# A change to a kernel

A Trainium2 kernel in Tile for eight cores. Each change is traced through the code before it is run; then its result is given, and at the end why.

## The inputs

From the reference program:

~~~python
kernel_name = 'mk_flamingo_gated_d1_seqx_r2_c3399b'
~~~

The reference program's inputs, by name, type and shape, before any split over the cores:

~~~text
x: bfloat16 [4, 1024, 1024]
ctx_2048: bfloat16 [4, 1024, 1024]
g_xattn: bfloat16 [1]
g_ffn: bfloat16 [1]
L0_xattn_Wq: bfloat16 [1024, 1024]
L0_xattn_bq: bfloat16 [1024]
L0_xattn_Wk: bfloat16 [1024, 1024]
L0_xattn_bk: bfloat16 [1024]
L0_xattn_Wv: bfloat16 [1024, 1024]
L0_xattn_bv: bfloat16 [1024]
L0_xattn_Wo: bfloat16 [1024, 1024]
L0_xattn_bo: bfloat16 [1024]
L0_ffn_w_gate: bfloat16 [1024, 64]
L0_ffn_w_shared_up: bfloat16 [1024, 512]
L0_ffn_w_shared_down: bfloat16 [256, 1024]
L0_ffn_w_up: bfloat16 [64, 1024, 256]
L0_ffn_w_down: bfloat16 [64, 128, 1024]
~~~

## The kernel

This version passes the check below.

~~~python
from contextlib import ExitStack
import numpy as np
import ml_dtypes
import concourse.tile as tile
from concourse import mybir, bass
from concourse.libnrt import PhysicalAddress, get_dma_mask_from_physical, logical_to_physical_core_id
from concourse.kernels.custom_comms.operand import DstId, remote_transfer
GROUPS = [list(range(8))]
F16 = mybir.dt.float16
BF = mybir.dt.bfloat16
F32 = mybir.dt.float32
I32 = mybir.dt.int32
U32 = mybir.dt.uint32
ACT = mybir.ActivationFunctionType
ALU = mybir.AluOpType
AX = mybir.AxisListType
CAP = 512.0
NX = 2
def input_shard_spec():
    s = (None, ("core_b", "hbm"), None)
    w = (("core_a", "core_b", "hbm"), None)
    e = (("core_b", "hbm"), None, None)
    return {"x": s, "ctx_2048": s, "L0_xattn_Wq": w, "L0_xattn_Wk": w, "L0_xattn_Wv": w, "L0_xattn_Wo": w,
            "L0_ffn_w_up": e, "L0_ffn_w_down": e}
def sends(tc, cc, sem, items):
    for arm in tc.SwitchCoreId([mybir.EngineType.Pool], n=128):
        r = arm.logical % 8
        base = arm.logical - r
        ps = arm.pa.phys
        for dst_rank, src, dst in items(r):
            pd = logical_to_physical_core_id(base + dst_rank, arm.node_id_4, trn_type="TRN2")
            pa = PhysicalAddress.from_phys(pd)
            m = get_dma_mask_from_physical(ps, pd)
            cc.remote_dma_fused([remote_transfer(dst_ids=[DstId(rid=pa.rid, pnc=pa.pnc)], dma_engine_mask=m,
                                                 remote_sem=sem.sem, src=src, dst=dst)])
def kernel(tc, ins, outs):
    nc = tc.nc
    nc.allow_low_precision(reason="fp16 activations").__enter__()
    nc.allow_non_contiguous_dma(reason="small").__enter__()
    V, S, G, P = nc.vector, nc.scalar, nc.gpsimd, nc.tensor
    out = outs[0]
    pid = nc.partition_id()
    SQ = nc.sync
    f16 = np.float16
    eye = np.eye(128, dtype=np.float32)
    c16 = np.zeros((128, 128 + 128 + 128 + 16 + 8 * 128 + 8 + 128), f16)
    c16[:, 0:128] = eye
    c16[:, 128:256] = np.triu(np.ones((128, 128)), 1)
    c16[:, 256:384] = 1.0
    c16[:, 384:400] = np.arange(16)[None]
    pp_, lo_ = np.arange(128)[:, None], np.arange(128)[None]
    for a in range(8):
        c16[:, 400 + a * 128:400 + (a + 1) * 128] = ((lo_ // 16 == a) & (lo_ % 16 == pp_ // 8))
    c16[:, 1424:1432] = (np.arange(8)[None] == pp_ % 8)
    for rq in range(4):
        for b in range(2):
            c16[:, 1432 + (rq * 2 + b) * 16:1432 + (rq * 2 + b) * 16 + 16] = (rq * 256 + pp_ * 2 + b + 1)
    t_io = nc.inline_tensor(np.broadcast_to(np.repeat(np.arange(16), 128)[None], (128, 2048)).astype(f16), name="t_io")
    t_c16 = nc.inline_tensor(c16, name="t_c16")
    t_idbf = nc.inline_tensor(eye.astype(ml_dtypes.bfloat16), name="t_idbf")
    cf = (1025 + np.arange(128, dtype=np.float32))[:, None].copy()
    t_cf = nc.inline_tensor(cf, name="t_cf")
    qm = np.zeros((8, 64, 8, 16), f16)
    km = np.zeros((9, 64, 8, 16), f16)
    for j in range(8):
        qm[j, :, j, :] = 60000.0
        km[j] = -60000.0
        km[j, :, j, :] = 0.0
    km[8] = 64.0
    t_qm = nc.inline_tensor(qm.reshape(8, 64, 128), name="t_qm")
    t_km = nc.inline_tensor(km.reshape(9, 64, 128), name="t_km")
    fl = np.zeros((8, 2), np.float32)
    fl[4:, 0] = 1.0
    fl[:4, 1] = 1.0
    t_fl = nc.inline_tensor(fl, name="t_fl")
    vd = nc.dram_tensor("vd", [512, 1024], F16)
    rec = [nc.dram_tensor(f"rec{h}", [8, 256, 1024], BF) for h in range(2)]
    xD = [nc.dram_tensor(f"xD{h}", [1024, 1024], F16) for h in range(2)]
    partD = [nc.dram_tensor(f"partD{h}", [3, 128, 2048], F16) for h in range(2)]
    acc = [nc.dram_tensor(f"acc{h}", [1024 + 128, 1024], F16) for h in range(2)]
    st = ExitStack()
    with st:
        cst = st.enter_context(tc.sbuf_pool(name="cst", bufs=1))
        ps = st.enter_context(tc.psum_pool(name="ps", bufs=1))
        stg = cst.tile([128, 8192], F16, name="stg")
        big = cst.tile([128, 4 * 8192], BF, name="big")
        mine = [cst.tile([128, 8, 32], F32, name=f"mine{h}") for h in range(2)]
        RTs = [cst.tile([128, 8, 2, 16], F32, name=f"RTs{h}") for h in range(2)]
        idbf = cst.tile([128, 128], BF, name="idbf")
        SQ.dma_start(out=idbf[:], in_=t_idbf[:])
        k16 = cst.tile([128, 1560], F16, name="k16")
        id16, tri, ones, iota = k16[:, 0:128], k16[:, 128:256], k16[:, 256:384], k16[:, 384:400]
        selA = k16[:, 400:1424].rearrange("p (a l) -> p a l", a=8)
        diag = k16[:, 1424:1432]
        tkr = k16[:, 1432:1560]
        kf = cst.tile([128, 1], F32, name="kf")
        def mm():
            return ps.tile([128, 512], F32, name="pm", tag="mm", bufs=2)
        ev = [0]
        def evac(o, i):
            ev[0] += 1
            if ev[0] % 2:
                V.tensor_copy(o, i)
            else:
                S.copy(o, i)
        rt = st.enter_context(tc.sbuf_pool(name="rt", bufs=1))
        x2 = [cst.tile([128, 2, 1024], F32, name=f"x2{h}") for h in range(2)]
        xn2T = [cst.tile([128, 8, 256], F16, name=f"xn2T{h}") for h in range(2)]
        with tc.collective(replica_groups=GROUPS, shared_outs=[big[:]] + [m[:] for m in mine] + [t[:] for t in partD] +
                           [t[:] for t in xD] + [t[:] for t in rec], sems=16) as cc:
            sm_w, sm_rt, sm_x, sm_p, sm_o = cc.sems[0:4], cc.sems[4:6], cc.sems[6:8], cc.sems[8:10], cc.sems[10:12]
            pa = ExitStack()
            qkv = pa.enter_context(tc.sbuf_pool(name="qkv", bufs=1, reuse_waits="tile"))
            pj = pa.enter_context(tc.sbuf_pool(name="pj", bufs=1, reuse_waits="tile"))
            V2 = qkv.tile([128, 64, 128], F16, name="V2")
            Qa = qkv.tile([128, 64, 128], F16, name="Qa")
            Ka = qkv.tile([128, 64, 128], F16, name="Ka")
            V2f, Qaf, Kaf = [t[:].rearrange("p r m -> p (r m)").bitcast(BF) for t in (V2, Qa, Ka)]
            wns = [Qaf[:, i * 1024:(i + 1) * 1024] for i in range(4)]
            wown = [Qaf[:, (4 + i) * 1024:(5 + i) * 1024] for i in range(4)]
            xn2 = [pj.tile([128, 2, 1024], F16, name=f"xn2{h}") for h in range(2)]
            ct = [stg[:, 0:2048].bitcast(BF).rearrange("p (b c) -> p b c", b=2), xn2[0][:].bitcast(BF)]
            xt = [stg[:, 2048:4096].bitcast(BF).rearrange("p (b c) -> p b c", b=2), xn2[1][:].bitcast(BF)]
            cT = [stg[:, 4096 + h * 2048:6144 + h * 2048].bitcast(BF).rearrange("p (c t) -> p c t", c=8) for h in range(2)]
            xgb = [stg[:, i * 1024:(i + 1) * 1024] for i in range(2)]
            yb = [stg[:, (2 + i) * 1024:(3 + i) * 1024] for i in range(2)]
            xgTb = [stg[:, (4 + i) * 1024:(5 + i) * 1024].rearrange("p (c t) -> p c t", c=8) for i in range(2)]
            bvo = pj.tile([128, 2, 1024], BF, name="bvo")
            bvb, bob = bvo[:, 0], bvo[:, 1]
            nat = pj.tile([128, 2, 1024], F16, name="nat")
            natn = [0]
            def natb():
                natn[0] += 1
                return nat[:, natn[0] % 2]
            wsu = [nat[:].rearrange("p b c -> p (b c)").bitcast(BF).rearrange("p (c e) -> p c e", c=4),
                   bvo[:].rearrange("p b c -> p (b c)").rearrange("p (c e) -> p c e", c=4)]
            wsdf = stg[:, 6144:8192].bitcast(BF)
            wsd = wsdf.rearrange("p (c e) -> p c e", c=2)
            wx = [(wsu[0].rearrange("p c e -> p (c e)"), bvb), (wsdf, bob)]
            qn = pid // 4
            def load_in(t, name, h):
                SQ.dma_start(out=t, in_=ins[name][bass.ds(qn + 2 * h, 1)].rearrange("n (p b) c -> p (n b) c", b=2))
            names = ("L0_xattn_Wk", "L0_xattn_Wv", "L0_xattn_Wq", "L0_xattn_Wo")
            SQ.dma_start(out=wns[0], in_=ins[names[0]][:])
            load_in(ct[0], "ctx_2048", 0)
            for i in range(1, 4):
                SQ.dma_start(out=wns[i], in_=ins[names[i]][:])
            load_in(xt[0], "x", 0)
            SQ.dma_start(out=k16[:], in_=t_c16[:])
            for i in range(4):
                tt = ps.tile([128, 8, 128], BF, name="tt", tag="tr", bufs=2)
                for c in range(8):
                    P.transpose(tt[:, c], wns[i][:, c * 128:c * 128 + 128], idbf[:])
                V.tensor_copy(wown[i], tt[:].rearrange("p c o -> p (c o)"))
                dst = big[:, i * 8192:(i + 1) * 8192].rearrange("p (r f) -> p r f", r=8)
                cc.remote_dma_broadcast_einops(dst, wown[i], remote_sem=sm_w[i], repeat="R p f -> S p R f")
                cc.wait_inc(sm_w[i], 16, acquire=[dst])
            wv = [big[:, i * 8192:(i + 1) * 8192].rearrange("p (o c m) -> p o c m", o=8, c=8) for i in range(4)]
            bqk = cst.tile([16, 128], BF, name="bqk")
            SQ.dma_start(out=bqk[0:8], in_=ins["L0_xattn_bq"][:].rearrange("(o p) -> o p", p=128))
            SQ.dma_start(out=bqk[8:16], in_=ins["L0_xattn_bk"][:].rearrange("(o p) -> o p", p=128))
            gtmp = cst.tile([128, 2], BF, name="gtmp")
            SQ.dma_start(out=gtmp[:, 0:1], in_=ins["g_xattn"][:].unsqueeze(0).to_broadcast([128, 1]))
            SQ.dma_start(out=gtmp[:, 1:2], in_=ins["g_ffn"][:].unsqueeze(0).to_broadcast([128, 1]))
            SQ.dma_start(out=bvb, in_=ins["L0_xattn_bv"][:].unsqueeze(0).to_broadcast([128, 1024]))
            SQ.dma_start(out=Ka[64:73], in_=t_km[:])
            for i in range(2):
                SQ.dma_start(out=Qa[64:72, i * 32:i * 32 + 32], in_=t_qm[:, i * 32:i * 32 + 32])
            SQ.dma_start(out=bob, in_=ins["L0_xattn_bo"][:].unsqueeze(0).to_broadcast([128, 1024]))
            G.memset(V2[:, :, 64:128], 1.0)
            tg = cst.tile([128, 2], F32, name="tg")
            S.preload_act_table_set("natural_log_exp_and_others")
            S.activation(tg[:], gtmp[:], ACT.Exp, scale=2.0)
            V.tensor_scalar(tg[:], tg[:], 1.0, None, op0=ALU.add)
            V.reciprocal(tg[:], tg[:])
            V.tensor_scalar(tg[:], tg[:], -2.0, 1.0, op0=ALU.mult, op1=ALU.add)
            bp = ps.tile([128, 16], BF, name="bp", tag="tr", bufs=2)
            P.transpose(bp[:], bqk[:], idbf[0:16, 0:16])
            bqkf = cst.tile([128, 2, 8], F32, name="bqkf")
            V.tensor_copy(bqkf[:].rearrange("p a o -> p (a o)"), bp[:])
            def layernorm(xin, xout, pool):
                stt = pool.tile([128, 2, 6], F32, name="stt", tag="stt", bufs=2)
                mv = pool.tile([128, 2], F32, name="mv", tag="mv", bufs=2)
                for h in range(2):
                    V.bn_stats(stt[:, h], xin[:, h * 512:h * 512 + 512])
                V.bn_aggr(mv[:], stt[:])
                rs = pool.tile([128, 1], F32, name="rs", tag="rs", bufs=2)
                V.tensor_scalar(rs[:], mv[:, 1:2], 1e-5, None, op0=ALU.add)
                S.activation(rs[:], rs[:], ACT.Ln)
                S.activation(rs[:], rs[:], ACT.Exp, scale=-0.5)
                V.tensor_scalar(xout, xin, mv[:, 0:1], rs[:], op0=ALU.subtract, op1=ALU.mult)
            xT = [None, None]
            def prep(h):
                for b in range(2):
                    t2 = ps.tile([128, 8, 128], BF, name="t2", tag="tr", bufs=2)
                    for c in range(8):
                        P.transpose(t2[:, c], ct[h][:, b, c * 128:c * 128 + 128], idbf[:])
                    evac(cT[h][:, :, b * 128:b * 128 + 128], t2[:])
                xT[h] = pj.tile([128, 8, 256], F16, name="xTh", tag="xaT", bufs=2)
                for b in range(2):
                    xn = natb()
                    layernorm(xt[h][:, b], xn, pj)
                    t1 = ps.tile([128, 8, 128], F16, name="t1", tag="tr", bufs=2)
                    for c in range(8):
                        P.transpose(t1[:, c], xn[:, c * 128:c * 128 + 128], id16)
                    evac(xT[h][:, :, b * 128:b * 128 + 128], t1[:])
                for b in range(2):
                    V.scalar_tensor_tensor(x2[h][:, b], bob, tg[:, 0:1], xt[h][:, b], op0=ALU.mult, op1=ALU.add)
            def proj_qk(dst, W, src, bi, lo, n):
                for oc in range(8):
                    pm = mm()
                    for c in range(8):
                        P.matmul(pm[:, 0:n], W[:, oc, c], src[:, c], start=c == 0, stop=c == 7)
                    for od in range(2):
                        o = dst[0:64].rearrange("p r (t h) -> p (r t) h", h=16)[:, lo:lo + n, 2 * oc + od]
                        i = pm[od * 64:od * 64 + 64, 0:n]
                        bb = bqkf[od * 64:od * 64 + 64, bi, oc:oc + 1]
                        if od:
                            S.activation(o, i, ACT.Identity, bias=bb)
                        else:
                            V.tensor_scalar(o, i, bb, None, op0=ALU.add)
            def proj(h):
                proj_qk(Ka, wv[0], cT[h], 1, h * 256, 256)
                for b2 in range(2):
                    b = 2 * h + b2
                    vs = natb()
                    for hf in range(2):
                        pm = mm()
                        for c in range(8):
                            P.matmul(pm[:], cT[h][:, c, b2 * 128:b2 * 128 + 128], wv[1][:, hf * 4:hf * 4 + 4, c, :], start=c == 0, stop=c == 7)
                        V.tensor_tensor(vs[:, hf * 512:hf * 512 + 512], pm[:], bvb[:, hf * 512:hf * 512 + 512], op=ALU.add)
                    SQ.dma_start(out=vd[b * 128:b * 128 + 128, :], in_=vs)
                    SQ.dma_start(out=V2[:, b * 16:b * 16 + 16, 0:64],
                                 in_=vd[b * 128:b * 128 + 128, :].rearrange("n (g d) -> (n g) d", d=64).rearrange("(r p) d -> p r d", p=128))
                proj_qk(Qa, wv[2], xT[h][:], 0, h * 256, 256)
                zt = pj.tile([128, 512], F16, name="zt", tag="zt", bufs=1)
                V.tensor_scalar(zt[:], vs[:, 0:512], 1e9, None, op0=ALU.is_gt)
                for i in range(9):
                    SQ.dma_start(out=acc[h][i * 128:i * 128 + 128, :].rearrange("p (a c) -> p a c", a=2), in_=zt[:].unsqueeze(1).to_broadcast([128, 2, 512]))
            aTs = []
            def attn(h):
                for b in range(2):
                    g0 = h * 32 + b * 16
                    nmax = pj.tile([128, 16], F32, name="nmax", tag="nmax", bufs=2)
                    for q in range(4):
                        pm = ps.tile([128, 4, 128], F32, name="psc", tag="sc", bufs=2)
                        for j in range(4):
                            g = g0 + q * 4 + j
                            P.matmul(pm[:, j], Qa[0:72, g], Ka[0:72, g], start=True, stop=True)
                        V.tensor_reduce(nmax[:, q * 4:q * 4 + 4], pm[:], axis=AX.X, op=ALU.max, negate=True)
                    nm16 = pj.tile([128, 16], F16, name="nm16", tag="nm16", bufs=2)
                    V.tensor_scalar(nm16[:], nmax[:], 1.0 / 64, None, op0=ALU.mult)
                    tm = ps.tile([16, 128], F16, name="tm", tag="tr", bufs=2)
                    P.transpose(tm[:], nm16[:], id16)
                    nmT = pj.tile([16, 128], F16, name="nmT", tag="nmT", bufs=2)
                    V.tensor_copy(nmT[:], tm[:])
                    SQ.dma_start(out=Qa[72:73, g0:g0 + 16, :], in_=nmT[:])
                aT = pj.tile([128, 8, 256], F16, name="aT", tag="xaT", bufs=2)
                aTs.append(aT)
                for q in range(8):
                    pm = ps.tile([128, 4, 128], F32, name="psc", tag="sc", bufs=2)
                    for j in range(4):
                        g = h * 32 + q * 4 + j
                        P.matmul(pm[:, j], Ka[0:73, g], Qa[0:73, g], start=True, stop=True)
                    pt = pj.tile([128, 4, 128], F16, name="pt", tag="pt", bufs=2)
                    S.activation(pt[:], pm[:], ACT.Exp)
                    pv = ps.tile([128, 4, 128], F32, name="pv", tag="pv", bufs=2)
                    for j in range(4):
                        g = h * 32 + q * 4 + j
                        P.matmul(pv[:, j], V2[:, g], pt[:, j], start=True, stop=True)
                    rl = pj.tile([64, 512], F32, name="rl", tag="rl", bufs=2)
                    S.activation(rl[:], pv[64:128].rearrange("p j m -> p (j m)"), ACT.Ln)
                    S.activation(rl[:], rl[:], ACT.Exp, scale=-1.0)
                    for od in range(2):
                        a = pv[0:64].rearrange("p j (t h) -> p (j t) h", h=16)[:, :, od::2].rearrange("p n h -> p h n")
                        r_ = rl[:].rearrange("p (n h) -> p n h", h=16)[:, :, od::2].rearrange("p n h -> p h n")
                        V.tensor_tensor(aT[od * 64:od * 64 + 64, :, q * 32:q * 32 + 32], a, r_, op=ALU.mult)
            def wo_ln2(h):
                aT = aTs[h]
                for b in range(2):
                    for hf in range(2):
                        pm = mm()
                        for c in range(8):
                            P.matmul(pm[:], aT[:, c, b * 128:b * 128 + 128], wv[3][:, hf * 4:hf * 4 + 4, c, :], start=c == 0, stop=c == 7)
                        sl = x2[h][:, b, hf * 512:hf * 512 + 512]
                        V.scalar_tensor_tensor(sl, pm[:], tg[:, 0:1], sl, op0=ALU.mult, op1=ALU.add)
                    layernorm(x2[h][:, b], xn2[h][:, b], cst)
                    t1 = ps.tile([128, 8, 128], F16, name="t1", tag="tr", bufs=2)
                    for c in range(8):
                        P.transpose(t1[:, c], xn2[h][:, b, c * 128:c * 128 + 128], id16)
                    evac(xn2T[h][:, :, b * 128:b * 128 + 128], t1[:])
            def gate(h):
                for b in range(2):
                    pg = ps.tile([128, 64], F32, name="pg", tag="sc", bufs=2)
                    for c in range(8):
                        P.matmul(pg[:], xn2T[h][:, c, b * 128:b * 128 + 128], wg[:, c], start=c == 0, stop=c == 7)
                    s = cst.tile([128, 64], F32, name="s", tag="s", bufs=2)
                    S.activation(s[:], pg[:], ACT.Exp, scale=-1.0)
                    V.tensor_scalar(s[:], s[:], 1.0, None, op0=ALU.add)
                    V.reciprocal(s[:], s[:])
                    m8 = cst.tile([128, 8], F32, name="m8", tag="m8", bufs=2)
                    V.max(m8[:], s[:])
                    sm = cst.tile([128, 1], F32, name="sm", tag="sm", bufs=2)
                    V.tensor_reduce(sm[:], m8[:, 0:6], axis=AX.X, op=ALU.add)
                    V.reciprocal(sm[:], sm[:])
                    V.memset(m8[:, 6:8], -1.0)
                    rp = cst.tile([128, 64], F32, name="rp", tag="rp", bufs=2)
                    V.match_replace(rp[:], m8[:], s[:], -2.0)
                    V.tensor_scalar(rp[:], rp[:], 0.0, None, op0=ALU.is_lt)
                    V.tensor_scalar(s[:], s[:], sm[:], 1e-30, op0=ALU.mult, op1=ALU.max)
                    for s2 in range(2):
                        V.tensor_tensor(RTs[h][:, s2 * 4:s2 * 4 + 4, b, :], s[:].rearrange("p (q e) -> p q e", q=4),
                                        rp[:].rearrange("p (q e) -> p q e", q=4), op=ALU.mult)
            qr = pid % 4
            base = [cst.tile([128, 16], F32, name=f"base{h}") for h in range(2)]
            def exchange(h):
                cc.remote_dma_broadcast_einops(mine[h][:], RTs[h][:].rearrange("p s b e -> p s (b e)"), remote_sem=sm_rt[h],
                                               rearrange="R p S f -> S p R f")
                cc.wait_inc(sm_rt[h], 16, acquire=[mine[h][:]])
                SQ.dma_start(out=xD[h][bass.ds(qr * 256, 256), :].rearrange("(p b) c -> p (b c)", b=2), in_=xn2[h][:].rearrange("p b c -> p (b c)"))
                def items(r):
                    dst = xD[h][(r % 4) * 256:(r % 4) * 256 + 256, :].rearrange("(p b) c -> p (b c)", b=2)
                    return [(r ^ k, xn2[h][:].rearrange("p b c -> p (b c)"), dst) for k in (1, 2, 3)]
                sends(tc, cc, sm_x[h], items)
                cc.wait_inc(sm_x[h], 48, acquire=[xD[h][:]])
            def swiglu(o, g, v, n):
                e1 = rt.tile([128, 256], F32, name="e1", tag="e1", bufs=2)
                e = e1[:, 0:n]
                S.activation(e, g, ACT.Exp, scale=-1.0)
                S.activation(e, e, ACT.Ln, bias=1.0)
                S.activation(e, e, ACT.Exp, scale=-1.0)
                V.tensor_tensor(e, e, g, op=ALU.mult)
                V.tensor_tensor(o, e, v, op=ALU.mult)
            def shared(h):
                hT = cst.tile([128, 2, 256], F16, name="hT", tag="hT", bufs=2)
                for k in range(2):
                    pm = mm()
                    for y in range(2):
                        for c in range(8):
                            P.matmul(pm[:, y * 256:y * 256 + 256], wsu[c // 4][:, c % 4, (y * 2 + k) * 128:(y * 2 + k) * 128 + 128], xn2T[h][:, c, :], start=c == 0, stop=c == 7)
                    swiglu(hT[:, k], pm[:, 256:512], pm[:, 0:256], 256)
                for b in range(2):
                    for hf in range(2):
                        pm = mm()
                        for k in range(2):
                            P.matmul(pm[:], hT[:, k, b * 128:b * 128 + 128], wsd[:, k, hf * 512:hf * 512 + 512], start=k == 0, stop=k == 1)
                        sl = x2[h][:, b, hf * 512:hf * 512 + 512]
                        V.scalar_tensor_tensor(sl, pm[:], tg[:, 1:2], sl, op0=ALU.mult, op1=ALU.add)
            def route(h):
                T = {}
                m3 = mine[h][:]
                mq = rt.tile([128, 4, 2, 16], F32, name="mq", tag="mq", bufs=1)
                mqf = mq[:].rearrange("p r b e -> p r (b e)")
                V.tensor_scalar(mqf, m3[:, 0:4], flg[:, 1:2], None, op0=ALU.mult)
                V.scalar_tensor_tensor(mqf, m3[:, 4:8], flg[:, 0:1], mqf, op0=ALU.mult, op1=ALU.add)
                mk = rt.tile([128, 4, 2, 16], F16, name="mk", tag="mk", bufs=1)
                V.tensor_scalar(mk[:], mq[:], 0.0, None, op0=ALU.is_gt)
                ma = rt.tile([128, 8, 2, 16], F16, name="ma", tag="ma", bufs=1)
                V.tensor_scalar(ma[:].rearrange("p r b e -> p r (b e)"), m3, 0.0, None, op0=ALU.is_gt)
                pc = ps.tile([128, 16, 16], F32, name="pc", tag="sc", bufs=2)
                P.matmul(pc[:].rearrange("p k e -> p (k e)"), ones, ma[:].rearrange("p r b e -> p (r b e)"), start=True, stop=True)
                cl = rt.tile([128, 2, 16], F32, name="cl", tag="cl", bufs=1)
                for q in range(2):
                    V.tensor_reduce(cl[:, q], pc[:, q * 8:q * 8 + 8].rearrange("p k e -> p e k"), axis=AX.X, op=ALU.add)
                if h == 0:
                    V.tensor_tensor(base[1][:], cl[:, 0], cl[:, 1], op=ALU.add)
                bs = rt.tile([128, 16], F32, name="bs", tag="bs", bufs=1)
                V.scalar_tensor_tensor(bs[:], cl[:, 0], flg[:, 0:1], base[h][:], op0=ALU.mult, op1=ALU.add)
                nq = rt.tile([128, 16], F32, name="nq", tag="nq", bufs=1)
                V.tensor_scalar(nq[:], cl[:, 0], flg[:, 1:2], None, op0=ALU.mult)
                V.scalar_tensor_tensor(nq[:], cl[:, 1], flg[:, 0:1], nq[:], op0=ALU.mult, op1=ALU.add)
                ms = rt.tile([128, 4, 16], F16, name="ms", tag="ms", bufs=1)
                V.tensor_tensor(ms[:], mk[:, :, 0], mk[:, :, 1], op=ALU.add)
                pp = ps.tile([128, 4, 16], F32, name="pp", tag="sc", bufs=2)
                P.matmul(pp[:], tri, ms[:], start=True, stop=False)
                for j in range(1, 4):
                    P.matmul(pp[:, j:4], ones, ms[:, 0:4 - j], start=False, stop=j == 3)
                pos = rt.tile([128, 4, 2, 16], F32, name="pos", tag="pos", bufs=1)
                V.tensor_copy(pos[:, :, 0], pp[:])
                V.tensor_tensor(pos[:, :, 1], pp[:], mk[:, :, 0], op=ALU.add)
                ok = rt.tile([128, 8, 16], F32, name="ok", tag="ok", bufs=1)
                w16 = rt.tile([128, 8, 16], F16, name="w16", tag="w16", bufs=1)
                posv = pos[:].rearrange("p r b e -> p (r b) e")
                V.tensor_tensor(ok[:], posv, bs[:].unsqueeze(1).to_broadcast([128, 8, 16]), op=ALU.add)
                V.scalar_tensor_tensor(w16[:].rearrange("p k e -> p (k e)"), ok[:].rearrange("p k e -> p (k e)"), CAP,
                                       mq[:].rearrange("p r b e -> p (r b e)"), op0=ALU.is_lt, op1=ALU.mult)
                p1 = rt.tile([128, 128], F32, name="p1", tag="p1", bufs=1)
                V.scalar_tensor_tensor(p1[:], pos[:].rearrange("p r b e -> p (r b e)"), 1.0, mk[:].rearrange("p r b e -> p (r b e)"),
                                       op0=ALU.add, op1=ALU.mult)
                pi = rt.tile([128, 128], I32, name="pi", tag="pi", bufs=1)
                V.tensor_scalar(pi[:], p1[:], -1.0, None, op0=ALU.add)
                ai = rt.tile([128, 128], I32, name="ai", tag="ai", bufs=1)
                bi = rt.tile([128, 128], I32, name="bi", tag="bi", bufs=1)
                V.tensor_scalar(ai[:], pi[:], 4, None, op0=ALU.arith_shift_right)
                V.tensor_scalar(bi[:], pi[:], 15, None, op0=ALU.bitwise_and)
                af = rt.tile([128, 128], F16, name="af", tag="af", bufs=1)
                bf_ = rt.tile([128, 128], F16, name="bf_", tag="bf_", bufs=1)
                V.tensor_copy(af[:], ai[:])
                V.tensor_copy(bf_[:], bi[:])
                afb = af[:].unsqueeze(1).to_broadcast([128, 16, 128])
                bfb = bf_[:].unsqueeze(1).to_broadcast([128, 16, 128])
                V.tensor_tensor(Bw, bf_[:].rearrange("p (m e) -> p m e", e=8).unsqueeze(1).to_broadcast([128, 16, 16, 8]),
                                iorep.rearrange("p a (m e) -> p a m e", e=8), op=ALU.is_equal)
                V.tensor_tensor(AV[:, 1], afb, iorep, op=ALU.is_equal)
                V.tensor_tensor(AV[:, 0], AV[:, 1], tkr.unsqueeze(1).to_broadcast([128, 16, 128]), op=ALU.mult)
                V.tensor_tensor(AV[:, 1], AV[:, 1], w16[:].rearrange("p k e -> p (k e)").unsqueeze(1).to_broadcast([128, 16, 128]), op=ALU.mult)
                LL = ps.tile([128, 2, 2, 2, 8], F32, name="LL", tag="sc", bufs=2)
                for eg in range(2):
                    L = ps.tile([128, 2, 16, 8], F32, name="L", tag="pv", bufs=2)
                    for k in range(8):
                        o_ = k * 16 + eg * 8
                        P.matmul(L[:], Bh[:, (k * 2 + eg) * 128:(k * 2 + eg) * 128 + 128], AV[:, :, :, o_:o_ + 8], start=k == 0, stop=k == 7)
                    Lm = rt.tile([128, 2, 16, 8], F16, name="Lm", tag="Lm", bufs=2)
                    V.tensor_tensor(Lm[:].rearrange("p v a e -> p (v a) e"), L[:].rearrange("p v a e -> p (v a) e"),
                                    diag.unsqueeze(1).to_broadcast([128, 32, 8]), op=ALU.mult)
                    for a in range(8):
                        P.matmul(LL[:, eg].rearrange("p v h e -> p (v h) e"), selA[:, a], Lm[:, :, a::8, :].rearrange("p v h e -> p (v h) e"), start=a == 0, stop=a == 7)
                NT = 16 + NX
                f = rt.tile([128, 2, NT], F32, name="f", tag="f", bufs=2)
                for eg in range(2):
                    V.tensor_copy(f[:, :, eg * 8:eg * 8 + 8], LL[:, eg, :, 0, :])
                fo = rt.tile([128, 2, 16], F32, name="fo", tag="fo", bufs=1)
                for eg in range(2):
                    V.tensor_copy(fo[:, :, eg * 8:eg * 8 + 8], LL[:, eg, :, 1, :])
                xe = rt.tile([128, 16], F32, name="xe", tag="xe", bufs=1)
                V.tensor_scalar(xe[:], nq[:], 128.0, None, op0=ALU.is_gt)
                cs = rt.tile([128, 2, 16], F32, name="cs", tag="cs", bufs=1)
                V.tensor_copy(cs[:, 0], xe[:])
                cur = 0
                for d in (1, 2, 4, 8):
                    V.tensor_copy(cs[:, 1 - cur, 0:d], cs[:, cur, 0:d])
                    V.tensor_tensor(cs[:, 1 - cur, d:16], cs[:, cur, d:16], cs[:, cur, 0:16 - d], op=ALU.add)
                    cur = 1 - cur
                exn = rt.tile([128, NX], F32, name="exn", tag="exn", bufs=1)
                for xi in range(NX):
                    mx = rt.tile([128, 16], F32, name="mx", tag="mx", bufs=2)
                    V.scalar_tensor_tensor(mx[:], cs[:, cur], float(xi + 1), xe[:], op0=ALU.is_equal, op1=ALU.mult)
                    t_ = rt.tile([128, 3, 16], F32, name="t_", tag="t_", bufs=2)
                    V.tensor_tensor(t_[:, 0:2], fo[:], mx[:].unsqueeze(1).to_broadcast([128, 2, 16]), op=ALU.mult)
                    V.tensor_tensor(t_[:, 2], mx[:], iota, op=ALU.mult)
                    r3 = rt.tile([128, 3], F32, name="r3", tag="r3", bufs=2)
                    V.tensor_reduce(r3[:], t_[:], axis=AX.X, op=ALU.add)
                    V.tensor_copy(f[:, :, 16 + xi], r3[:, 0:2])
                    V.tensor_copy(exn[:, xi:xi + 1], r3[:, 2:3])
                exi = rt.tile([128, NX], I32, name="exi", tag="exi", bufs=2)
                V.tensor_copy(exi[:], exn[:])
                gi = rt.tile([128, NT], U32, name="gi", tag="gi", bufs=2)
                V.tensor_scalar(gi[:], f[:, 0], -1.0, 0.0, op0=ALU.add, op1=ALU.max)
                si = rt.tile([128, NT], U32, name="si", tag="si", bufs=2)
                z_ = rt.tile([128, NT], F32, name="z_", tag="z_", bufs=1)
                V.tensor_scalar(z_[:], f[:, 0], 0.0, kf[:, 0:1], op0=ALU.is_equal, op1=ALU.mult)
                V.scalar_tensor_tensor(si[:], f[:, 0], -1.0, z_[:], op0=ALU.add, op1=ALU.add)
                return gi, si, f, exi
            def moe(h, R):
                gi, si, f, exi = R
                tiles = list(range(16)) + [16 + i for i in range(NX)]
                for n, t in enumerate(tiles):
                    if t < 16:
                        wu, wd = WU[t], WD[t]
                    else:
                        xi = t - 16
                        ev_ = SQ.value_load(exi[0:1, xi:xi + 1], min_val=0, max_val=15)
                        wu = wx[xi][0].rearrange("p (c m) -> p c m", c=8)
                        wd = wx[xi][1]
                        SQ.dma_start(out=wu, in_=ins["L0_ffn_w_up"][bass.ds(ev_, 1)].rearrange("n (c p) m -> p (n c) m", p=128))
                        SQ.dma_start(out=wd, in_=ins["L0_ffn_w_down"][bass.ds(ev_, 1)].rearrange("n p m -> p (n m)"))
                    xg = xgb[n % 2]
                    G.indirect_dma_start(out=xg, out_offset=None, in_=xD[h][:], in_offset=bass.IndirectOffsetOnAxis(ap=gi[:, t:t + 1], axis=0))
                    tp = ps.tile([128, 8, 128], F16, name="tp", tag="tr", bufs=2)
                    for c in range(8):
                        P.transpose(tp[:, c], xg[:, c * 128:c * 128 + 128], id16)
                    xgT = xgTb[n % 2]
                    V.tensor_copy(xgT, tp[:])
                    pu = mm()
                    for y in range(2):
                        for c in range(8):
                            P.matmul(pu[:, y * 128:y * 128 + 128], wu[:, c, y * 128:y * 128 + 128], xgT[:, c], start=c == 0, stop=c == 7)
                    hh = rt.tile([128, 128], F16, name="hh", tag="hh", bufs=2)
                    swiglu(hh[:], pu[:, 0:128], pu[:, 128:256], 128)
                    y = yb[n % 2]
                    for hf in range(2):
                        pd = ps.tile([128, 512], F32, name="pd", tag="pv", bufs=2)
                        P.matmul(pd[:], hh[:], wd[:, hf * 512:hf * 512 + 512], start=True, stop=True)
                        S.activation(y[:, hf * 512:hf * 512 + 512], pd[:], ACT.Copy, scale=f[:, 1, t:t + 1])
                    G.indirect_dma_start(out=acc[h][:], out_offset=bass.IndirectOffsetOnAxis(ap=si[:, t:t + 1], axis=0),
                                         in_=y, in_offset=None, compute_op=ALU.add)
            def ret(h):
                def items(r):
                    o = []
                    for k in (1, 2, 3):
                        d = (r ^ k) % 4
                        o.append((r ^ k, acc[h][d * 256:d * 256 + 256, :].rearrange("(p b) c -> p (b c)", b=2), partD[h][k - 1]))
                    return o
                sends(tc, cc, sm_p[h], items)
                own = aTs[0][:].rearrange("p c t -> p (c t)")
                prts = [xn2[0][:].rearrange("p c t -> p (c t)"), aTs[1][:].rearrange("p c t -> p (c t)")]
                SQ.dma_start(out=own, in_=acc[h][bass.ds(qr * 256, 256), :].rearrange("(p b) c -> p (b c)", b=2))
                cc.wait_inc(sm_p[h], 16 * 3, acquire=[partD[h][:]])
                for i in range(3):
                    t = prts[i % 2]
                    SQ.dma_start(out=t, in_=partD[h][i])
                    V.tensor_tensor(own, own, t, op=ALU.add)
                ob = xn2[1][:].rearrange("p c t -> p (c t)").bitcast(BF)
                V.scalar_tensor_tensor(ob, own, tg[:, 1:2], x2[h][:].rearrange("p b c -> p (b c)"), op0=ALU.mult, op1=ALU.add)
                sends(tc, cc, sm_o[h], lambda r: [(0, ob, rec[h][r].rearrange("(p b) c -> p (b c)", b=2))])
            def final(h):
                with tc.If(pid == 0):
                    cc.wait_inc(sm_o[h], 16 * 4 + 8 * 4, acquire=[rec[h][:]])
                    of = out[:].rearrange("n t c -> (n t) c")
                    for r in range(8):
                        SQ.dma_start(out=of[h * 2048 + r * 256:h * 2048 + r * 256 + 256], in_=rec[h][r])
            SQ.dma_start(out=kf[:], in_=t_cf[:])
            flg = cst.tile([128, 2], F32, name="flg")
            wg = cst.tile([128, 8, 64], BF, name="wg")
            V.memset(base[0][:], 0.0)
            scrA = big[:, 0:8192].bitcast(F16)
            AV = scrA[:, 0:4096].rearrange("p (v a m) -> p v a m", v=2, a=16)
            Bh = scrA[:, 4096:6144]
            Bw = Bh.rearrange("p (m b e) -> p b m e", b=16, e=8)
            iorep = scrA[:, 6144:8192].rearrange("p (a m) -> p a m", a=16)
            WU, WD = [None] * 16, [None] * 16
            for k in range(2):
                for i in range(4):
                    e, o = i + 9 * k, k * 4096
                    WU[e] = (V2f if i < 2 else Qaf)[:, o + (i % 2) * 2048:o + (i % 2) * 2048 + 2048]
                    WD[e] = Kaf[:, o + i * 1024:o + i * 1024 + 1024]
            for i in range(5):
                WU[4 + i] = big[:, 8192 + i * 3072:8192 + i * 3072 + 2048]
                WD[4 + i] = big[:, 8192 + i * 3072 + 2048:8192 + i * 3072 + 3072]
            for i in range(3):
                WU[13 + i] = big[:, 24576 + i * 3072:24576 + i * 3072 + 2048]
                WD[13 + i] = big[:, 24576 + i * 3072 + 2048:24576 + i * 3072 + 3072] if i < 2 else big[:, 23552:24576]
            WU = [w.rearrange("p (c m) -> p c m", c=8) for w in WU]
            def loadw(lo, hi):
                for e in range(lo, hi):
                    SQ.dma_start(out=WU[e], in_=ins["L0_ffn_w_up"][e].rearrange("(c p) m -> p c m", p=128))
                    SQ.dma_start(out=WD[e], in_=ins["L0_ffn_w_down"][e])
            prep(0)
            load_in(ct[1], "ctx_2048", 1)
            load_in(xt[1], "x", 1)
            proj(0)
            prep(1)
            attn(0)
            SQ.dma_start(out=flg[:], in_=t_fl[bass.ds(pid, 1), :].to_broadcast([128, 2]))
            SQ.dma_start(out=wg[:], in_=ins["L0_ffn_w_gate"][:].rearrange("(c p) e -> p c e", p=128))
            wo_ln2(0)
            gate(0)
            exchange(0)
            proj(1)
            SQ.dma_start(out=scrA[:, 6144:8192], in_=t_io[:])
            loadw(0, 9)
            R0 = route(0)
            attn(1)
            wo_ln2(1)
            gate(1)
            exchange(1)
            for c in range(2):
                SQ.dma_start(out=wsu[c], in_=ins["L0_ffn_w_shared_up"][c * 512:c * 512 + 512].rearrange("(c p) e -> p c e", p=128))
            SQ.dma_start(out=wsd, in_=ins["L0_ffn_w_shared_down"][:].rearrange("(c p) e -> p c e", p=128))
            loadw(9, 16)
            shared(0)
            shared(1)
            moe(0, R0)
            R1 = route(1)
            ret(0)
            moe(1, R1)
            final(0)
            ret(1)
            final(1)
            pa.close()
~~~

## The check

Each version is built for the chip and then run in the instruction-level simulator with its race detector on. The run must end, and the outputs must be finite and agree with the reference within bounds. A version can fail by a data race, a semaphore race, a deadlock, NaN or inf, wrong values, a read of memory that it has not written, or a refusal by the build. The simulator fills memory that was never written with NaN and refuses most reads of bytes that still belong to an earlier tile. Tile gives a tile its slot at its first write; tiles of one tag take their slots in the order in which the code first writes them, while other ready work may be reordered; a deadlock over slots is found when the kernel is built.

## Change 1, to the kernel above

~~~diff
--- before.py
+++ after.py
@@ -219,8 +219,9 @@
                             S.activation(o, i, ACT.Identity, bias=bb)
                         else:
                             V.tensor_scalar(o, i, bb, None, op0=ALU.add)
+                    yield
             def proj(h):
-                proj_qk(Ka, wv[0], cT[h], 1, h * 256, 256)
+                yield from proj_qk(Ka, wv[0], cT[h], 1, h * 256, 256)
                 for b2 in range(2):
                     b = 2 * h + b2
                     vs = natb()
@@ -229,16 +230,18 @@
                         for c in range(8):
                             P.matmul(pm[:], cT[h][:, c, b2 * 128:b2 * 128 + 128], wv[1][:, hf * 4:hf * 4 + 4, c, :], start=c == 0, stop=c == 7)
                         V.tensor_tensor(vs[:, hf * 512:hf * 512 + 512], pm[:], bvb[:, hf * 512:hf * 512 + 512], op=ALU.add)
+                        yield
                     SQ.dma_start(out=vd[b * 128:b * 128 + 128, :], in_=vs)
                     SQ.dma_start(out=V2[:, b * 16:b * 16 + 16, 0:64],
                                  in_=vd[b * 128:b * 128 + 128, :].rearrange("n (g d) -> (n g) d", d=64).rearrange("(r p) d -> p r d", p=128))
-                proj_qk(Qa, wv[2], xT[h][:], 0, h * 256, 256)
+                yield from proj_qk(Qa, wv[2], xT[h][:], 0, h * 256, 256)
+            def zero(h):
                 zt = pj.tile([128, 512], F16, name="zt", tag="zt", bufs=1)
-                V.tensor_scalar(zt[:], vs[:, 0:512], 1e9, None, op0=ALU.is_gt)
+                V.tensor_scalar(zt[:], nat[:, 0, 0:512], 1e9, None, op0=ALU.is_gt)
                 for i in range(9):
                     SQ.dma_start(out=acc[h][i * 128:i * 128 + 128, :].rearrange("p (a c) -> p a c", a=2), in_=zt[:].unsqueeze(1).to_broadcast([128, 2, 512]))
             aTs = []
-            def attn(h):
+            def attn_max(h):
                 for b in range(2):
                     g0 = h * 32 + b * 16
                     nmax = pj.tile([128, 16], F32, name="nmax", tag="nmax", bufs=2)
@@ -248,6 +251,7 @@
                             g = g0 + q * 4 + j
                             P.matmul(pm[:, j], Qa[0:72, g], Ka[0:72, g], start=True, stop=True)
                         V.tensor_reduce(nmax[:, q * 4:q * 4 + 4], pm[:], axis=AX.X, op=ALU.max, negate=True)
+                        yield
                     nm16 = pj.tile([128, 16], F16, name="nm16", tag="nm16", bufs=2)
                     V.tensor_scalar(nm16[:], nmax[:], 1.0 / 64, None, op0=ALU.mult)
                     tm = ps.tile([16, 128], F16, name="tm", tag="tr", bufs=2)
@@ -255,15 +259,18 @@
                     nmT = pj.tile([16, 128], F16, name="nmT", tag="nmT", bufs=2)
                     V.tensor_copy(nmT[:], tm[:])
                     SQ.dma_start(out=Qa[72:73, g0:g0 + 16, :], in_=nmT[:])
+            def attn(h):
                 aT = pj.tile([128, 8, 256], F16, name="aT", tag="xaT", bufs=2)
                 aTs.append(aT)
-                for q in range(8):
+                def scores(q):
                     pm = ps.tile([128, 4, 128], F32, name="psc", tag="sc", bufs=2)
                     for j in range(4):
                         g = h * 32 + q * 4 + j
                         P.matmul(pm[:, j], Ka[0:73, g], Qa[0:73, g], start=True, stop=True)
                     pt = pj.tile([128, 4, 128], F16, name="pt", tag="pt", bufs=2)
                     S.activation(pt[:], pm[:], ACT.Exp)
+                    return pt
+                def values(q, pt):
                     pv = ps.tile([128, 4, 128], F32, name="pv", tag="pv", bufs=2)
                     for j in range(4):
                         g = h * 32 + q * 4 + j
@@ -275,6 +282,13 @@
                         a = pv[0:64].rearrange("p j (t h) -> p (j t) h", h=16)[:, :, od::2].rearrange("p n h -> p h n")
                         r_ = rl[:].rearrange("p (n h) -> p n h", h=16)[:, :, od::2].rearrange("p n h -> p h n")
                         V.tensor_tensor(aT[od * 64:od * 64 + 64, :, q * 32:q * 32 + 32], a, r_, op=ALU.mult)
+                pt = scores(0)
+                for q in range(8):
+                    nx = scores(q + 1) if q < 7 else None
+                    yield
+                    values(q, pt)
+                    pt = nx
+                    yield
             def wo_ln2(h):
                 aT = aTs[h]
                 for b in range(2):
@@ -284,11 +298,13 @@
                             P.matmul(pm[:], aT[:, c, b * 128:b * 128 + 128], wv[3][:, hf * 4:hf * 4 + 4, c, :], start=c == 0, stop=c == 7)
                         sl = x2[h][:, b, hf * 512:hf * 512 + 512]
                         V.scalar_tensor_tensor(sl, pm[:], tg[:, 0:1], sl, op0=ALU.mult, op1=ALU.add)
+                        yield
                     layernorm(x2[h][:, b], xn2[h][:, b], cst)
                     t1 = ps.tile([128, 8, 128], F16, name="t1", tag="tr", bufs=2)
                     for c in range(8):
                         P.transpose(t1[:, c], xn2[h][:, b, c * 128:c * 128 + 128], id16)
                     evac(xn2T[h][:, :, b * 128:b * 128 + 128], t1[:])
+                    yield
             def gate(h):
                 for b in range(2):
                     pg = ps.tile([128, 64], F32, name="pg", tag="sc", bufs=2)
@@ -339,6 +355,7 @@
                         for c in range(8):
                             P.matmul(pm[:, y * 256:y * 256 + 256], wsu[c // 4][:, c % 4, (y * 2 + k) * 128:(y * 2 + k) * 128 + 128], xn2T[h][:, c, :], start=c == 0, stop=c == 7)
                     swiglu(hT[:, k], pm[:, 256:512], pm[:, 0:256], 256)
+                    yield
                 for b in range(2):
                     for hf in range(2):
                         pm = mm()
@@ -346,6 +363,7 @@
                             P.matmul(pm[:], hT[:, k, b * 128:b * 128 + 128], wsd[:, k, hf * 512:hf * 512 + 512], start=k == 0, stop=k == 1)
                         sl = x2[h][:, b, hf * 512:hf * 512 + 512]
                         V.scalar_tensor_tensor(sl, pm[:], tg[:, 1:2], sl, op0=ALU.mult, op1=ALU.add)
+                        yield
             def route(h):
                 T = {}
                 m3 = mine[h][:]
@@ -454,7 +472,12 @@
             def moe(h, R):
                 gi, si, f, exi = R
                 tiles = list(range(16)) + [16 + i for i in range(NX)]
-                for n, t in enumerate(tiles):
+                N = len(tiles)
+                def gather(n):
+                    t = tiles[n]
+                    G.indirect_dma_start(out=xgb[n % 2], out_offset=None, in_=xD[h][:], in_offset=bass.IndirectOffsetOnAxis(ap=gi[:, t:t + 1], axis=0))
+                def front(n):
+                    t = tiles[n]
                     if t < 16:
                         wu, wd = WU[t], WD[t]
                     else:
@@ -464,11 +487,9 @@
                         wd = wx[xi][1]
                         SQ.dma_start(out=wu, in_=ins["L0_ffn_w_up"][bass.ds(ev_, 1)].rearrange("n (c p) m -> p (n c) m", p=128))
                         SQ.dma_start(out=wd, in_=ins["L0_ffn_w_down"][bass.ds(ev_, 1)].rearrange("n p m -> p (n m)"))
-                    xg = xgb[n % 2]
-                    G.indirect_dma_start(out=xg, out_offset=None, in_=xD[h][:], in_offset=bass.IndirectOffsetOnAxis(ap=gi[:, t:t + 1], axis=0))
                     tp = ps.tile([128, 8, 128], F16, name="tp", tag="tr", bufs=2)
                     for c in range(8):
-                        P.transpose(tp[:, c], xg[:, c * 128:c * 128 + 128], id16)
+                        P.transpose(tp[:, c], xgb[n % 2][:, c * 128:c * 128 + 128], id16)
                     xgT = xgTb[n % 2]
                     V.tensor_copy(xgT, tp[:])
                     pu = mm()
@@ -477,6 +498,9 @@
                             P.matmul(pu[:, y * 128:y * 128 + 128], wu[:, c, y * 128:y * 128 + 128], xgT[:, c], start=c == 0, stop=c == 7)
                     hh = rt.tile([128, 128], F16, name="hh", tag="hh", bufs=2)
                     swiglu(hh[:], pu[:, 0:128], pu[:, 128:256], 128)
+                    return hh, wd
+                def back(n, hh, wd):
+                    t = tiles[n]
                     y = yb[n % 2]
                     for hf in range(2):
                         pd = ps.tile([128, 512], F32, name="pd", tag="pv", bufs=2)
@@ -484,7 +508,22 @@
                         S.activation(y[:, hf * 512:hf * 512 + 512], pd[:], ACT.Copy, scale=f[:, 1, t:t + 1])
                     G.indirect_dma_start(out=acc[h][:], out_offset=bass.IndirectOffsetOnAxis(ap=si[:, t:t + 1], axis=0),
                                          in_=y, in_offset=None, compute_op=ALU.add)
-            def ret(h):
+                gather(0)
+                gather(1)
+                prev = None
+                for n in range(N):
+                    cur = front(n)
+                    if n + 2 < N:
+                        gather(n + 2)
+                    yield
+                    if prev:
+                        back(n - 1, *prev)
+                        yield
+                    prev = cur
+                back(N - 1, *prev)
+                yield
+            own = lambda: aTs[0][:].rearrange("p c t -> p (c t)")
+            def ret_send(h):
                 def items(r):
                     o = []
                     for k in (1, 2, 3):
@@ -492,16 +531,16 @@
                         o.append((r ^ k, acc[h][d * 256:d * 256 + 256, :].rearrange("(p b) c -> p (b c)", b=2), partD[h][k - 1]))
                     return o
                 sends(tc, cc, sm_p[h], items)
-                own = aTs[0][:].rearrange("p c t -> p (c t)")
+                SQ.dma_start(out=own(), in_=acc[h][bass.ds(qr * 256, 256), :].rearrange("(p b) c -> p (b c)", b=2))
+            def ret_add(h):
                 prts = [xn2[0][:].rearrange("p c t -> p (c t)"), aTs[1][:].rearrange("p c t -> p (c t)")]
-                SQ.dma_start(out=own, in_=acc[h][bass.ds(qr * 256, 256), :].rearrange("(p b) c -> p (b c)", b=2))
                 cc.wait_inc(sm_p[h], 16 * 3, acquire=[partD[h][:]])
                 for i in range(3):
                     t = prts[i % 2]
                     SQ.dma_start(out=t, in_=partD[h][i])
-                    V.tensor_tensor(own, own, t, op=ALU.add)
+                    V.tensor_tensor(own(), own(), t, op=ALU.add)
                 ob = xn2[1][:].rearrange("p c t -> p (c t)").bitcast(BF)
-                V.scalar_tensor_tensor(ob, own, tg[:, 1:2], x2[h][:].rearrange("p b c -> p (b c)"), op0=ALU.mult, op1=ALU.add)
+                V.scalar_tensor_tensor(ob, own(), tg[:, 1:2], x2[h][:].rearrange("p b c -> p (b c)"), op0=ALU.mult, op1=ALU.add)
                 sends(tc, cc, sm_o[h], lambda r: [(0, ob, rec[h][r].rearrange("(p b) c -> p (b c)", b=2))])
             def final(h):
                 with tc.If(pid == 0):
@@ -535,36 +574,59 @@
                 for e in range(lo, hi):
                     SQ.dma_start(out=WU[e], in_=ins["L0_ffn_w_up"][e].rearrange("(c p) m -> p c m", p=128))
                     SQ.dma_start(out=WD[e], in_=ins["L0_ffn_w_down"][e])
+            def run(*gs):
+                for g in gs:
+                    for _ in g:
+                        pass
+            def take(g, n):
+                for _ in range(n):
+                    next(g, None)
             prep(0)
             load_in(ct[1], "ctx_2048", 1)
             load_in(xt[1], "x", 1)
-            proj(0)
+            run(proj(0))
             prep(1)
-            attn(0)
+            zero(0)
+            zero(1)
             SQ.dma_start(out=flg[:], in_=t_fl[bass.ds(pid, 1), :].to_broadcast([128, 2]))
             SQ.dma_start(out=wg[:], in_=ins["L0_ffn_w_gate"][:].rearrange("(c p) e -> p c e", p=128))
-            wo_ln2(0)
+            p1 = proj(1)
+            for _ in attn_max(0):
+                take(p1, 1)
+            for _ in attn(0):
+                pass
+            run(wo_ln2(0))
             gate(0)
             exchange(0)
-            proj(1)
+            run(p1)
             SQ.dma_start(out=scrA[:, 6144:8192], in_=t_io[:])
             loadw(0, 9)
-            R0 = route(0)
-            attn(1)
-            wo_ln2(1)
-            gate(1)
-            exchange(1)
             for c in range(2):
                 SQ.dma_start(out=wsu[c], in_=ins["L0_ffn_w_shared_up"][c * 512:c * 512 + 512].rearrange("(c p) e -> p c e", p=128))
             SQ.dma_start(out=wsd, in_=ins["L0_ffn_w_shared_down"][:].rearrange("(c p) e -> p c e", p=128))
+            run(attn_max(1))
+            R0 = route(0)
+            m0 = moe(0, R0)
+            for _ in attn(1):
+                take(m0, 1)
+            for _ in wo_ln2(1):
+                take(m0, 1)
+            gate(1)
+            exchange(1)
             loadw(9, 16)
-            shared(0)
-            shared(1)
-            moe(0, R0)
+            take(m0, 4)
+            run(shared(0))
+            take(m0, 4)
+            run(shared(1))
             R1 = route(1)
-            ret(0)
-            moe(1, R1)
+            run(m0)
+            ret_send(0)
+            m1 = moe(1, R1)
+            take(m1, 10)
+            ret_add(0)
+            run(m1)
+            ret_send(1)
             final(0)
-            ret(1)
+            ret_add(1)
             final(1)
             pa.close()
~~~

### Trace

1. Hunks in order.
 - `proj_qk` and `proj` become generators (tag `mm`, buffers `Ka`, `Qa`, `V2`, `vd`).
 - `zero(h)` takes over the clearing of `acc[h]` and reads `nat[:, 0, 0:512]` (tag `zt`).
 - `attn` splits into `attn_max` and `attn`, with `scores(q+1)` written before `values(q)` (tags `sc`, `pt`, `pv`, `rl`).
 - `wo_ln2` and `shared` gain yields.
 - `moe` splits into `gather`, `front` and `back` (`xgb`, `yb`, `xgTb`, tags `hh`, `tr`, `mm`, `pv`).
 - `ret` splits into `ret_send` and `ret_add`.
 - The driver interleaves `p1` with `attn_max(0)`, `m0` with `attn(1)` and `wo_ln2(1)`, and `m1` around `ret_add(0)`. The `wsu`/`wsd` loads move up, while `loadw(9, 16)` still stands after `exchange(1)`.

2. Who writes `nat[:, 0, 0:512]` before `zero(0)`? `natb()` runs twice in `prep(0)`, twice in `proj(0)` and twice in `prep(1)`, so both halves are written. `> 1e9` then gives 0. Tag `zt` has one slot; the second tile follows the nine DMAs of the first. `zero(0)` and `zero(1)` are written before any accumulate into `acc`, so the clearing is sound.

3. `proj(1)` interleaving: `attn_max(0)` yields 4 times per `b`, 8 in all, and each trip takes one step of `p1`. That emits the eight `oc` trips of the K projection into `Ka`, groups 32 to 63. `attn_max(0)` reads groups 0 to 31. The rest of `p1` runs at `run(p1)`, before `loadw(0, 9)` overwrites `big[8192:...]`. `vs` stays valid, since no other `natb()` call falls between its halves.

4. Does tag `xaT` with 2 slots still work? The order is xT0, xT1, aT0, aT1. aT0 takes xT0's slot after `proj(0)`; aT1 takes xT1's after `run(p1)`. All readers of the old tiles come earlier in the code.

5. `attn` pipelining: `pt` has 2 slots, holding q and q+1. `scores(q+2)` is written after `values(q)`, which releases the slot. `sc` score tiles are consumed by the Exp inside `scores`. No slot cycle appears.

6. `moe` pipelining: `gather(n + 2)` overwrites `xgb[n % 2]` after `front(n)` has transposed it. `hh` has 2 slots; `front(n+1)` follows `back(n-1)`. `stg[:, 0:6144]`, under `xgb`, `yb` and `xgTb`, held `ct[0]`, `xt[0]` and `cT[0]`, all finished with by `proj(0)`. This part is consistent.

7. Moved shared weights: `wsu[0]` is `nat`, `wsu[1]` is `bvo`, and `wsd` lies over `cT[1]`. Their last other readers are in `proj(1)` and `prep(1)`, both before the new load position. Tiles 16 and 17 overwrite them only later; step 9 gives the count.

8. Which weights does early `m0` need? `loadw(0, 9)` covers experts 0 to 8. Experts 0 to 3 lie in the first halves of `V2f`, `Qaf` and `Kaf` (elements 0 to 4095, groups 0 to 31), finished with after `attn(0)`. Experts 4 to 8 lie in `big[:, 8192:23552]`, where `wv[1]` and `wv[2]` were. Experts 9 to 12 lie in the second halves: `e, o = i + 9 * k, k * 4096`. Those hold `attn(1)` data until `loadw(9, 16)`. How far does `m0` get before that call?

9. Counting the steps. `attn(1)` yields twice per q over 8 values, 16 in all. `wo_ln2(1)` yields 2 + 1 per `b`, 6 in all. Each yield does `take(m0, 1)`, so 22 steps are emitted before `gate(1)`, `exchange(1)` and `loadw(9, 16)`.
 In `moe`, step 1 is `front(0)`, step 2 is `front(1)`, and step 3 is `back(0)`. In general step 2n is `front(n)` and step 2n+1 is `back(n-1)`.
 Step 16 is `front(8)`, with loaded weights. Step 18 is `front(9)`, 20 is `front(10)`, 21 is `back(9)` and 22 is `front(11)`. All four come before the load of experts 9 to 15.
 The two later `take(m0, 4)` calls reach step 30, `front(15)`. Both `shared` calls are emitted by then, which closes step 7: `front(16)` comes after them.

10. What does `front(9)` read? `WU[9]` is `V2f[:, 4096:6144]`, groups 32 to 47 of `V2`. Those bytes were written: columns 64 to 127 by `G.memset(V2[:, :, 64:128], 1.0)`, columns 0 to 63 by the `vd` DMA. The read is therefore of initialised bytes, but it takes fp16 values of V as bf16 expert weights. Dependencies follow code order, so the later DMA into `WU[9]` waits for this read rather than feeding it. `hh` for tile 9 is computed from the wrong weights.

11. What does `back(9)` read? `WD[9]` is `Kaf[:, 4096:5120]`, groups 32 to 39 of `Ka`, on all 128 partitions through `P.matmul(pd[:], hh[:], wd[:, hf * 512:hf * 512 + 512], ...)`.
 The writers of those groups before step 21 are `proj_qk(Ka, ...)` on `dst[0:64]` and `SQ.dma_start(out=Ka[64:73], in_=t_km[:])` on partitions 64 to 72. Is there another writer of partitions 73 to 127? `wns` and `wown` sit in `Qaf`, not `Kaf`. The row-72 DMA goes to `Qa`. `loadw(0, 9)` fills only `Kaf[:, 0:4096]`. The printed code has no other writer.
 So 55 partitions by 1024 elements are read before any write. With `hh` using all 128 partitions as contraction rows, those bytes enter every sum.

12. Could reordering put the load first? The load is written after the matmul that reads the same bytes, so it is a write-after-read against that matmul and is held behind it. The fault holds on every schedule.

13. Remaining places. `front(11)` also reads `Qaf` second-half bytes, with mask constants 60000 taken as bf16; this is later than step 21. `ret_send(0)` follows `run(m0)`, so all adds into `acc[0]` precede it. `ret_add(0)` uses `xn2[0]`, `aTs[0]` and `aTs[1]`, none of which `m1` touches. The semaphore counts, 48 for `sm_x` and `sm_p`, are unchanged.

14. Weighing: two faults come from one cause, `m0` running 22 steps before `loadw(9, 16)`. `front(9)` gives finite-or-large wrong numbers, visible only in a comparison at the end, though an overflow in its Exp cannot be excluded. `back(9)` reads `Ka` partitions 73 to 127, which nothing has written, and the check stops there. The NaN fill would otherwise spread through `pd` to `acc[0]`. The forecast is a read of never-written memory, with NaN as the nearest alternative label.

Verdict before the run: it reads memory that it has not written, or goes out of bounds (chance of passing: 2 in 100).

### Result

The version produced NaN or inf.

~~~text
concourse.bass_interp.WorkerFailure: Worker process crashed during simulation: 1 (exit code 1), 2 (exit code 1), 3 (exit code 1), 4 (exit code 1), 5 (exit code 1), 6 (exit code 1), 7 (exit code 1), 8 (exit code 1)
Worker 1 raised bass_rust.NonfiniteError: dt.float32@pm_2331_set:[[512, 128], [1, 128]]_acted has 2320 nonfinite elements, 14.16015625%
(The other workers' errors are in this exception's `raised`, and on stderr.)
~~~

## Trying a fix

Step 9 names the fault, and step 14 allows the Exp overflow. The 128 by 128 view of `pm` fits `pu[:, 0:128]` in `swiglu`; 2320 of 16384 is 14.16%. Likely `front(9)` or `front(10)`, before `back(9)`. Experts 9 to 12 must be loaded between `attn(1)` and step 18.

~~~diff
--- before.py
+++ after.py
@@ -610,9 +610,10 @@
             for _ in attn(1):
                 take(m0, 1)
+            loadw(9, 13)
             for _ in wo_ln2(1):
                 take(m0, 1)
             gate(1)
             exchange(1)
-            loadw(9, 16)
+            loadw(13, 16)
             take(m0, 4)
             run(shared(0))
~~~

`attn(1)` takes 16 steps, ending at `front(8)`; its reads of `V2`, `Qa` and `Ka` are all written before the new load. `wo_ln2(1)` then reaches step 22, `front(11)`, with its weights loaded. Experts 13 to 15 overlay `wv[2]` and `wv[3]`, so they stay behind `wo_ln2(1)`, and `front(13)` is step 26. No tile or semaphore count changes. The remaining risk is a fault in the later interleaving that the crash hid. Chance of passing: 90 in 100.

The patched version passed the check.

The pass confirms that splitting the load removes the crash; it does not show which tile raised it, and the patched version was not run on a chip. The patch cures the fault and keeps every interleaving of the change. "Experts 9 to 12 must be loaded between `attn(1)` and step 18" is too strict: experts 10 to 12 are due by steps 20, 22 and 24, and expert 9's bytes are free after `values(3)`.

## Why change 1 failed

A load written later cannot feed an earlier read; this follows from the code's order. In the first kernel `loadw(9, 16)` preceded all of `moe(0, R0)`, which kept every expert's weights ahead of their use.

A chip would be harmed: the failing code multiplies tokens of experts 9 to 11 by attention data. In plain arithmetic an infinite `Exp` would end as 0 after the following `Ln` and `Exp`.

The trace in hindsight. The forecast was right on the root, `m0` running ahead of `loadw(9, 16)`, but the verdict named a read of never-written memory where the run gave NaN or inf. Step 9 decided it, and its counts stand on recounting: 16 and 6 yields, `front(9)` at 18, `back(9)` at 21.

One sentence of step 9 is false: "Both `shared` calls are emitted by then". At step 30 only `shared(0)` has been emitted; `run(shared(1))` follows the second `take(m0, 4)`, still before `front(16)` at step 32, so the conclusion holds.

Step 14 is false twice. "finite-or-large wrong numbers, visible only in a comparison at the end": a nonfinite value at the `Exp` of a `moe` gate stopped the run, whichever tile it was, so the weights read too early did not stay hidden until the comparison. "nothing has written, and the check stops there": the reported tile `pm` belongs to a `front`, not to `back(9)`, likely at step 18 or 20.

The second fault, unwritten `Ka` partitions 73 to 127 read by `back(9)`, is gone from the patched version, which loads `WD[9]` on all partitions before step 21. The result bears out the doubt in step 14 that the `Exp` of a gate could go nonfinite, though not for which tile; it leaves that unwritten read unshown.

To carry over. When a loop becomes a generator stepped inside other loops, count the steps taken before each weight load and check that no step uses a weight whose load is written later.
